# A change to a kernel

A Trainium2 kernel in Tile for eight cores. Each change is traced through the code before it is run; then its result is given, and at the end why.

## The inputs

From the reference program:

~~~python
kernel_name = 'mk_macaron_d1_jaxref_r8_60d043'
_drawn_inputs = setup_float32
def setup_float32(seed: int=0):
    np.random.seed(seed)
    _w = jnp.asarray
    def _L0_attn_setup():
        import jax, jax.numpy as jnp
        import numpy as np
        B, N, DIM = (2, 256, 256)
        HEADS, DIM_HEAD, GQA = (16, 64, 4)
        KV_HEADS = HEADS // GQA
        DIM_INNER = HEADS * DIM_HEAD
        KV_INNER = KV_HEADS * DIM_HEAD
        THETA = 10000.0
        def _rotate_half(t):
            t1, t2 = jnp.split(t, 2, axis=-1)
            return jnp.concatenate([-t2, t1], axis=-1)
        key = jax.random.key(0)
        k1, k2, k3 = jax.random.split(key, 3)
        x = jax.random.normal(k1, (B, N, DIM), dtype=jnp.float32)
        gamma = jnp.ones((DIM,), dtype=jnp.float32)
        w_qkv = jax.random.normal(k2, (DIM, DIM_INNER + 2 * KV_INNER), dtype=jnp.float32) * DIM ** (-0.5)
        w_out = jax.random.normal(k3, (DIM_INNER, DIM), dtype=jnp.float32) * DIM_INNER ** (-0.5)
        return {'x': x, 'gamma': gamma, 'w_qkv': w_qkv, 'w_out': w_out}
    _L0_attn_in = _L0_attn_setup()
    def _L0_ffn_setup():
        import jax, jax.numpy as jnp
        import numpy as np
        DIM_IN = 256
        DIM_HIDDEN = 1024
        key = jax.random.key(0)
        k_x, k_g, k_u, k_d = jax.random.split(key, 4)
        s_in = 1.0 / np.sqrt(DIM_IN)
        s_hid = 1.0 / np.sqrt(DIM_HIDDEN)
        x = jax.random.normal(k_x, (4, 256, DIM_IN), dtype=jnp.float32)
        w_gate = jax.random.uniform(k_g, (DIM_HIDDEN, DIM_IN), jnp.float32, -s_in, s_in)
        w_up = jax.random.uniform(k_u, (DIM_HIDDEN, DIM_IN), jnp.float32, -s_in, s_in)
        w_down = jax.random.uniform(k_d, (DIM_IN, DIM_HIDDEN), jnp.float32, -s_hid, s_hid)
        return {'x': x, 'w_gate': w_gate, 'w_up': w_up, 'w_down': w_down}
    _L0_ffn_in = _L0_ffn_setup()
    _d = {'L0_attn_x': _L0_attn_in['x'], 'L0_attn_gamma': _L0_attn_in['gamma'], 'L0_attn_w_qkv': _L0_attn_in['w_qkv'], 'L0_attn_w_out': _L0_attn_in['w_out'], 'L0_ffn_w_gate': _L0_ffn_in['w_gate'], 'L0_ffn_w_up': _L0_ffn_in['w_up'], 'L0_ffn_w_down': _L0_ffn_in['w_down']}
    _x0 = _d['L0_attn_x']
    _d['L0_attn_x'] = jax.random.normal(jax.random.fold_in(jax.random.key(0), 1), (8, 256, 256), dtype=_x0.dtype)
    del _x0
    return _d
def setup_float32(seed=0):
    import zlib
    import numpy as np
    out = dict(_drawn_inputs(seed))
    spreads = {'L0_attn_gamma': (1.0, 0.2)}
    factors = {}
    for name, (base, spread) in spreads.items():
        noise = np.random.default_rng([zlib.crc32(name.encode()), seed]).standard_normal(out[name].shape)
        drawn = base * np.exp(spread * noise) if base else spread * noise
        out[name] = jnp.asarray(drawn.astype(out[name].dtype))
    for name, factor in factors.items():
        out[name] = (out[name] * factor).astype(out[name].dtype)
    return out
def setup_inputs():
    return {k: jnp.asarray(v).astype(jnp.bfloat16) for k, v in setup_float32(0).items()}
~~~

## The kernel

This version passes the check below.

~~~python
import itertools
import ml_dtypes
import numpy as np
from concourse import mybir
from concourse.libnrt import (
    PhysicalAddress,
    get_dma_mask_from_physical,
    logical_to_physical_core_id,
)
from concourse.masks import make_identity
BF = mybir.dt.bfloat16
F32 = mybir.dt.float32
ALU = mybir.AluOpType
ACT = mybir.ActivationFunctionType
ORDER = (
    "warm.PE.0 fill.PE bn10.V ra1.PE.1 ra0.PE.2 bn11.V Tu.PE.3 fill.PE ag10.V fill.PE ag11.V "
    "ve10.V fill.PE eTu.V fill.PE pw10.P Twg0a.PE.4 ve11.V pw11.P Twg0b.PE bu.P xn10.V T10.PE.5 "
    "ewg0.V Td.PE.6 eT10.A Twg1a.PE.7 eTd.A Twg1b.PE xn11.V gf00.PE.3 ewg1.V T11.PE.5 bd.P "
    "uf00.PE.4 sgf00.A gf01.PE.6 eT11.A hf00.V uf01.PE.0 sgf01.A gf10.PE.7 hf01.V dn10a.PE "
    "sgf10.A uf10.PE.3 dn10b.PE hf10.V wrk.A gf11.PE.5 bn20.V uf11.PE.4 sgf11.A ag20.V xg20.V "
    "pw20.P dn11a.PE tbE.A hf11.V rf20.P T20.PE.6 rh20.P eT20.V rb20.PE.0 dn11b.PE cs0.V x10.A "
    "k0.PE.7 bn21.V q00.PE.3 ag21.V ek0.A xg21.V pw21.P rp0.PE.5 v0.PE.4 eq00.A t20.V T21.PE.6 "
    "rf21.P q01.PE.0 rh21.P t10.V eT21.A qc00.P qs00.V x11.A rb21.PE.2 k1.PE.7 eq01.A kc0.V "
    "ks0.V q11.PE.3 cs1.V ev0.A qs01.V ek1.A S000.PE.61 qc01.V eq11.A t21.V q10.PE.0 x000.A "
    "t11.V qs11.V S010.PE.24 x010.A m00.P ks1.V kc1.V eq10.A v1.PE.7 qc11.V m01.P av00.PE.3 "
    "x020.A S111.PE.61 qc10.V qs10.P x030.A rc00.V ev1.V S110.PE.02 on00.V x131.A av01.PE.4 "
    "m03.V m02.P x130.A ot00.PE.7 S100.PE.31 rc01.V eo00.V x120.A m13.P on01.V av02.PE.2 x100.A "
    "av03.PE.7 pj00.PE rc02.V rc03.V S101.PE.40 on02.V x121.A on03.V x110.A ot01.PE.3 m12.P "
    "ot03.PE.2 x101.A ot02.PE.6 eo01.V av13.PE.7 eo03.V av12.PE.1 x111.A eo02.V m10.P rc13.V "
    "pj03.PE rc12.V tbS.A pj01.PE on13.V pj02.PE m11.P on12.V av10.PE.3 bn30.V ot12.PE.4 "
    "av11.PE.2 rc10.V ag30.V ot13.PE.6 on10.V x20.A rp1.PE.0 eo13.A ve30.V rc11.V ot10.PE.7 "
    "xm30.V pw30.P eo12.A pj13.PE on11.V eo10.A T30.PE.1 flag1.V rb30.PE.5 ot11.PE.3 et30.A "
    "pj10.PE eo11.V flagm.PE.6 pj12.PE eT30.V pj11.PE flag2.V gs00.PE.4 bn31.V gs01.PE.2 ag31.V "
    "x21.A ve31.V sgs00.A pw31.P xm31.V us00.PE.7 sgs01.A us01.PE.1 hs00.V T31.PE.3 rb31.PE.5 "
    "hs01.V et31.A dn30a.PE.6 eT31.V dn30b.PE yo0.V "
)
TAIL = (
    "gs10.PE.0 us10.PE.4 sgs10.A gs11.PE.2 hs10.V ubs11.PE.7 sgs11.A uas11.PE.3 dn31p.PE.1 "
    "has11.V hbs11.V dn31q.PE dn31r.PE yo1.V "
)
def input_shard_spec():
    eight = ("core_a", "core_b", "hbm")
    return {
        "L0_attn_x": (eight, None, None),
        "L0_ffn_w_up": (eight, None),
        "L0_ffn_w_down": (None, eight),
    }
def _consts():
    inv = 10000.0 ** (-(np.arange(0, 64, 2, dtype=np.float32) / 64))
    fr = inv[np.arange(128) % 32][:, None] * np.arange(256, dtype=np.float32)[None, :]
    mask = (np.arange(128)[:, None] <= np.arange(128)[None, :]).astype(np.float32)
    return np.concatenate([np.cos(fr), np.sin(fr), mask], axis=1).astype(ml_dtypes.bfloat16)
def kernel(tc, ins, outs):
    nc = tc.nc
    x_d = ins["L0_attn_x"]
    out = outs[0]
    cst_d = nc.inline_tensor(_consts(), name="rope_consts")
    S2 = range(2)
    with (
        tc.sbuf_pool(name="w", bufs=1) as wp,
        tc.psum_pool(name="ps", bufs=1) as pp,
    ):
        def sb(shape, name, dt=BF):
            return wp.tile(shape, dt, name=name)
        def sb2(shape, name, dt=BF):
            return [sb(shape, f"{name}{s}", dt) for s in S2]
        banks = []
        turn = itertools.cycle(range(8))
        def bank(shape, name, dt=F32):
            k = banks.pop(0) if banks else next(turn)
            return pp.tile(shape, dt, name=name, tag=f"b{k}", bufs=1)
        xin = sb([128, 2, 256], "xin")
        wg = sb([128, 8, 256], "wg")
        wu = sb([128, 256], "wu")
        wd = sb([128, 2, 128], "wd")
        uT = sb([128, 2, 128], "uT")
        dT = sb([128, 256], "dT")
        wqkv = sb([128, 2, 1536], "wqkv")
        wo = sb([128, 8, 256], "wo")
        cst = sb([128, 640], "cst")
        gam = sb([128, 256], "gam")
        wgT = sb([128, 2, 1024], "wgT")
        wuT = sb([128, 8, 256], "wuT")
        wdT = sb([128, 8, 256], "wdT")
        wrk = sb([128, 2, 4, 64], "wrk")
        ident = sb([128, 128], "ident")
        ident2 = sb([128, 128], "ident2")
        mhalf = sb([128, 1], "mhalf", F32)
        V = sb([128, 2, 4, 65], "V")
        warm = sb([128, 512], "warm")
        trig2 = cst[:, 0:512].rearrange("p (k t) -> p k t", k=2)
        mask = cst[:, 512:640]
        RMAX = (4 * 1e-5 / 2.56e26) ** -0.5
        wg_d = ins["L0_ffn_w_gate"][:, :].rearrange("(t p) d -> p t d", p=128)
        wo_d = ins["L0_attn_w_out"][:, :].rearrange("(i s kv d) c -> s i d kv c", i=2, s=2, kv=4, d=64)
        gam_d = ins["L0_attn_gamma"][:].unsqueeze(0).to_broadcast([128, 256])
        wqkv_d = ins["L0_attn_w_qkv"][:, :].rearrange("(c p) h -> p c h", p=128)
        nc.sync.dma_start(out=xin[:], in_=x_d[0].rearrange("(s p) d -> p s d", p=128))
        nc.scalar.dma_start(out=wu[:], in_=ins["L0_ffn_w_up"][:, :])
        nc.sync.dma_start(out=wg[:, 0:4, :], in_=wg_d[:, 0:4, :])
        nc.sync.dma_start(out=wg[:, 4:8, :], in_=wg_d[:, 4:8, :])
        nc.sync.dma_start(
            out=wd[:], in_=ins["L0_ffn_w_down"][:, :].rearrange("(c p) h -> p c h", p=128)
        )
        nc.sync.dma_start(out=gam[:], in_=gam_d)
        nc.scalar.preload_act_table(ACT.Silu)
        def later_loads(after):
            loads = [
                nc.sync.dma_start(out=wqkv[:, :, 1024:1536], in_=wqkv_d[:, :, 1024:1536]),
                nc.sync.dma_start(out=cst[:], in_=cst_d[:, :]),
                nc.sync.dma_start(out=wqkv[:, :, 0:1024], in_=wqkv_d[:, :, 0:1024]),
            ]
            for s in S2:
                for i in S2:
                    loads.append(nc.sync.dma_start(
                        out=wo[s * 64 : s * 64 + 64, :, :].rearrange("d (kv i) c -> i d kv c", i=2)[i],
                        in_=wo_d[s, i],
                    ))
            for ld in loads:
                tc.add_manual_dep(
                    ld.ins, after.ins.name,
                    mybir.DependencyInfo(mybir.DependencyClass.Sync, mybir.DependencyReason.DATA),
                    reason="behind the broadcasts")
        NEAR, FAR = range(1, 4), range(4, 8)
        gat = [[sb([128, len(g), 256], f"gat{s}{k}") for k, g in enumerate((NEAR, FAR))] for s in S2]
        landing = [wuT[:], wdT[:]] + [g[:] for p in gat for g in p]
        yo = sb2([128, 256], "yo")
        x1 = sb2([128, 256], "x1")
        x2 = sb2([128, 256], "x2", F32)
        xT1 = sb2([128, 2, 128], "xT1")
        xT2 = sb2([128, 2, 128], "xT2")
        xT3 = sb2([128, 2, 128], "xT3")
        xTc = sb2([128, 2, 128], "xTc")
        rw = sb2([128, 1], "rw", F32)
        rh = {f"{n}{s}": sb([128, 1], f"rh{n}{s}") for n in "23" for s in S2}
        csr = sb2([128, 2, 128], "csr")
        h1 = sb2([128, 8, 128], "h1")
        h2 = sb2([128, 8, 128], "h2")
        qb = sb2([128, 8, 128], "qb")
        kb = sb2([128, 4, 128], "kb")
        qc = sb2([128, 8, 128], "qc")
        qs = sb2([128, 8, 128], "qs")
        kc = sb2([128, 2, 128], "kc")
        ks = sb2([128, 2, 128], "ks")
        t1 = sb2([128, 4, 128], "t1")
        t2 = sb2([128, 4, 128], "t2")
        oT = sb2([128, 8, 128], "oT")
        stt = {f"{n}{s}": sb([128, 6], f"st{n}{s}", F32) for n in "123" for s in S2}
        mvt = {f"{n}{s}": sb([128, 2], f"mv{n}{s}", F32) for n in "123" for s in S2}
        vet = {f"{n}{s}": sb([128, 1], f"ve{n}{s}", F32) for n in "123" for s in S2}
        rst = {f"{n}{s}": sb([128, 1], f"rs{n}{s}", F32) for n in "123" for s in S2}
        xnt = {f"{n}{s}": sb([128, 256], f"xn{n}{s}") for n in "123" for s in S2}
        B = {}
        Pt = {}
        on = {}
        rcall = sb([128, 2, 16], "rcall", F32)
        def copy(e, dst, src):
            return (nc.vector.tensor_copy if e == "V" else nc.scalar.copy)(dst, src)
        def mul(o, a, b, e="V"):
            (nc.gpsimd if e == "P" else nc.vector).tensor_tensor(out=o, in0=a, in1=b, op=ALU.mult)
        def trig(t, s, n):
            return csr[s][:, t, :].unsqueeze(1).to_broadcast([128, n, 128])
        STEP = {}
        SPLIT = ("s11",)
        def step(name, fn):
            STEP[name] = fn
        def f_warm(e):
            B["warm"] = w = bank([128, 512], "warmps")
            for _ in range(4):
                nc.tensor.matmul(w[:], lhsT=warm[:, 0:128], rhs=warm[:], start=True, stop=True)
        step("warm", f_warm)
        step("fill", lambda e: nc.tensor.matmul(
            B["warm"][:, 0:128], lhsT=warm[:, 0:128], rhs=warm[:, 0:128], start=True, stop=True))
        def mk_share(k, src, own, every, sem):
            def tr(e):
                B["T" + k] = tp = bank([128, 256], "T" + k, BF)
                for c in S2:
                    nc.tensor.transpose(tp[:, c * 128 : c * 128 + 128], src[c], ident[:])
            def ev(e):
                i = copy(e, own, B["T" + k][:])
                if k == "d":
                    later_loads(i)
            def send(e):
                inc = cc.remote_dma_broadcast_einops(
                    every[:], own, remote_sem=cc.sems[sem], repeat="R p f -> S p R f")
                cc.wait_inc(cc.sems[sem], inc, acquire=[every[:]])
            step("T" + k, tr)
            step("eT" + k, ev)
            step("b" + k, send)
        mk_share("u", [wu[:, 0:128], wu[:, 128:256]], uT[:].rearrange("p c q -> p (c q)"), wuT, 4)
        mk_share("d", [wd[:, 0, :], wd[:, 1, :]], dT[:], wdT, 5)
        def ln_src(n, s):
            return xin[:, s, :] if n == "1" else B[f"y{1 if n == '2' else 2}{s}"][:]
        def mk_ln(n, s):
            i = f"{n}{s}"
            src = lambda: ln_src(n, s)
            st, mv, ve, rs, xn = stt[i], mvt[i], vet[i], rst[i], xnt[i]
            dst = {"1": xT1, "2": xT2, "3": xTc}[n][s]
            step("bn" + i, lambda e: nc.vector.bn_stats(out=st[:], in_=src()))
            step("ag" + i, lambda e: nc.vector.bn_aggr(out=mv[:], in_=st[:]))
            if n != "2":
                step("ve" + i, lambda e: nc.vector.tensor_scalar_add(ve[:], mv[:, 1:2], 1e-5))
            if n == "1":
                step("xn" + i, lambda e: nc.vector.tensor_scalar(
                    out=xn[:], in0=src(), scalar1=mv[:, 0:1], scalar2=rs[:, 0:1],
                    op0=ALU.subtract, op1=ALU.mult))
            if n == "2":
                step("xg" + i, lambda e: nc.vector.scalar_tensor_tensor(
                    out=xn[:], in0=src(), scalar=mv[:, 0:1], in1=gam[:],
                    op0=ALU.subtract, op1=ALU.mult))
                step("rf" + i, lambda e: nc.gpsimd.tensor_scalar_min(rs[:], rw[s][:], RMAX))
                step("rh" + i, lambda e: nc.gpsimd.tensor_scalar_min(rh[i][:], rw[s][:], RMAX))
            if n == "3":
                step("xm" + i, lambda e: nc.vector.tensor_scalar(
                    out=xn[:], in0=x2[s][:], scalar1=mv[:, 0:1], scalar2=None, op0=ALU.subtract))
            pw_out = {"1": lambda: rs, "2": lambda: rw[s], "3": lambda: rh[i]}[n]()
            pw_in = mv[:, 1:2] if n == "2" else ve[:]
            step("pw" + i, lambda e: nc.gpsimd.tensor_tensor(
                out=pw_out[:], in0=pw_in, in1=mhalf[:], op=ALU.pow))
            def tr(e):
                B["T" + i] = tp = bank([128, 2, 128], "T" + i, BF)
                for c in S2:
                    nc.tensor.transpose(tp[:, c, :], xn[:, c * 128 : c * 128 + 128], ident[:])
            def rb(e):
                B["rb" + i] = bank([128, 128], "rb" + i)
                nc.tensor.matmul(
                    B["rb" + i][:], lhsT=rh[i][:, 0:1].to_broadcast([128, 128]), rhs=ident[:],
                    start=True, stop=True)
            step("T" + i, tr)
            step(("et" if n == "3" else "eT") + i, lambda e: copy(e, dst[:], B["T" + i][:]))
            if n != "1":
                step("rb" + i, rb)
            if n == "2":
                step(f"cs{s}", lambda e: nc.vector.tensor_tensor(
                    out=csr[s][:], in0=trig2[:, :, s * 128 : s * 128 + 128],
                    in1=B["rb" + i][:].unsqueeze(1).to_broadcast([128, 2, 128]), op=ALU.mult))
            if n == "3":
                step("eT" + i, lambda e: nc.vector.tensor_tensor(
                    out=xT3[s][:], in0=xTc[s][:], in1=B["rb" + i][:].unsqueeze(1).to_broadcast([128, 2, 128]),
                    op=ALU.mult))
        for n in "123":
            for s in S2:
                mk_ln(n, s)
        def mk_wgu(k, w, wT, half):
            i = f"w{k}{half}"
            def tr(tiles):
                def f(e):
                    if tiles[0] == 0:
                        B[i] = bank([128, 2, 4, 128], i, BF)
                    for c in S2:
                        for t in tiles:
                            nc.tensor.transpose(
                                B[i][:, c, t, :], w[:, half * 4 + t, c * 128 : c * 128 + 128], ident[:])
                return f
            step("T" + i + "a", tr((0, 1)))
            step("T" + i + "b", tr((2, 3)))
            step("e" + i, lambda e: copy(
                e, wT[:, :, half * 512 : half * 512 + 512],
                B[i][:].rearrange("p c t q -> p c (t q)")))
        for half in S2:
            mk_wgu("g", wg, wgT, half)
        w_g = lambda t, c: wgT[:, c, t * 128 : t * 128 + 128]
        w_u = lambda t, c: wuT[:, t, c * 128 : c * 128 + 128]
        def mk_up(nm, s, xT, h, j):
            i = f"{nm}{s}{j}"
            sg = sb([128, 4, 128], "sg" + i)
            def proj(k, w, a0, n):
                def f(e):
                    B[k + i] = p = bank([128, n, 128], k + i)
                    for a in range(n):
                        t = j * 4 + a0 + a
                        for c in S2:
                            nc.tensor.matmul(
                                p[:, a, :], lhsT=w(t, c), rhs=xT[:, c, :],
                                start=(c == 0), stop=(c == 1))
                return f
            def prod(k, a0, n):
                return lambda e: mul(
                    h[:, j * 4 + a0 : j * 4 + a0 + n, :], B[k + i][:], sg[:, a0 : a0 + n, :])
            step("g" + i, proj("g", w_g, 0, 4))
            step("sg" + i, lambda e: nc.scalar.activation(out=sg[:], in_=B["g" + i][:], func=ACT.Silu))
            if i in SPLIT:
                for k, a0 in (("ua", 0), ("ub", 2)):
                    step(k + i, proj(k, w_u, a0, 2))
                    step("h" + k[1] + i, prod(k, a0, 2))
            else:
                step("u" + i, proj("u", w_u, 0, 4))
                step("h" + i, prod("u", 0, 4))
        for s in S2:
            for j in S2:
                mk_up("f", s, xT1[s], h1[s], j)
                mk_up("s", s, xT3[s], h2[s], j)
        def down(y, h, half, first):
            for t in range(half * 4, half * 4 + 4):
                nc.tensor.matmul(y, lhsT=h[:, t, :], rhs=wdT[:, t, :], start=(first and t == 0), stop=(t == 7))
        def mk_down(s):
            def a3(e):
                B[f"y3{s}"] = bank([128, 256], f"y3{s}")
                down(B[f"y3{s}"][:], h2[s], 0, True)
            def part(tiles):
                def f(e):
                    if tiles[0] == 0:
                        B["y31"] = bank([128, 256], "y31")
                    for t in tiles:
                        nc.tensor.matmul(
                            B["y31"][:], lhsT=h2[1][:, t, :], rhs=wdT[:, t, :], start=(t == 0), stop=(t == 7))
                return f
            if s == 1:
                for k, tiles in (("p", (0, 1, 2, 3)), ("q", (4, 5)), ("r", (6, 7))):
                    step("dn31" + k, part(tiles))
            step(f"dn1{s}a", lambda e: down(B[f"y1{s}"][:], h1[s], 0, False))
            step(f"dn1{s}b", lambda e: down(B[f"y1{s}"][:], h1[s], 1, False))
            if s == 0:
                step("dn30a", a3)
                step("dn30b", lambda e: down(B["y30"][:], h2[0], 1, True))
            step(f"yo{s}", lambda e: nc.vector.scalar_tensor_tensor(
                out=yo[s][:], in0=B[f"y3{s}"][:], scalar=0.5, in1=x2[s][:], op0=ALU.mult, op1=ALU.add))
            step(f"x1{s}", lambda e: nc.scalar.activation(
                out=x1[s][:], in_=B[f"y1{s}"][:], func=ACT.Copy, scale=0.5))
            step(f"x2{s}", lambda e: nc.scalar.copy(x2[s][:], B[f"y2{s}"][:]))
        def f_wrk(e):
            wk = wqkv[:, :, 1024:1280].rearrange("p c (v h d) -> p c v h d", v=4, h=2)
            wr = wrk[:].rearrange("p c v (h d) -> p c v h d", h=2)
            if e == "A":
                nc.scalar.mul(wr[:, :, :, 0, :], wk[:, :, :, 1, :], -1.0)
                nc.scalar.copy(wr[:, :, :, 1, :], wk[:, :, :, 0, :])
            else:
                nc.gpsimd.tensor_scalar_mul(wr[:, :, :, 0, :], wk[:, :, :, 1, :], -1.0)
                nc.gpsimd.tensor_copy(wr[:, :, :, 1, :], wk[:, :, :, 0, :])
        step("wrk", f_wrk)
        def mk_qkv(s):
            def k_(e):
                B[f"k{s}"] = kp = bank([128, 4, 128], f"kp{s}")
                for i in range(4):
                    for c in S2:
                        if i < 2:
                            w = wqkv[:, c, 1024 + i * 128 : 1024 + i * 128 + 128]
                        else:
                            w = wrk[:, c, 2 * (i - 2) : 2 * (i - 2) + 2, :]
                        nc.tensor.matmul(
                            kp[:, i, :], lhsT=w, rhs=xT2[s][:, c, :], start=(c == 0), stop=(c == 1))
            def q_(hf):
                def f(e):
                    B[f"q{s}{hf}"] = qp = bank([128, 4, 128], f"qp{s}{hf}")
                    for i in range(4):
                        t = 2 * i + hf
                        for c in S2:
                            nc.tensor.matmul(
                                qp[:, i, :], lhsT=wqkv[:, c, t * 128 : t * 128 + 128],
                                rhs=xT2[s][:, c, :], start=(c == 0), stop=(c == 1))
                return f
            def v_(e):
                B[f"v{s}"] = vp = bank([128, 4, 64], f"vp{s}")
                for c in S2:
                    nc.tensor.matmul(
                        vp[:], lhsT=xT2[s][:, c, :], rhs=wqkv[:, c, 1280:1536],
                        start=(c == 0), stop=(c == 1))
            step(f"k{s}", k_)
            step(f"ek{s}", lambda e: copy(e, kb[s][:], B[f"k{s}"][:]))
            step(f"t1{s}", lambda e: mul(t1[s][:], kb[s][:], trig(0, s, 4)))
            step(f"t2{s}", lambda e: mul(t2[s][:], kb[s][:], trig(1, s, 4)))
            step(f"kc{s}", lambda e: nc.vector.tensor_tensor(
                out=kc[s][:], in0=t1[s][:, 0:2, :], in1=t2[s][:, 2:4, :], op=ALU.add))
            step(f"ks{s}", lambda e: nc.vector.tensor_tensor(
                out=ks[s][:], in0=t2[s][:, 0:2, :], in1=t1[s][:, 2:4, :], op=ALU.subtract))
            step(f"v{s}", v_)
            def ev(e):
                o, i_, sc = V[:, s, :, 0:64], B[f"v{s}"][:], rst[f"2{s}"][:, 0:1]
                if e == "V":
                    nc.vector.tensor_scalar_mul(o, i_, sc)
                else:
                    nc.scalar.activation(out=o, in_=i_, func=ACT.Copy, scale=sc)
            step(f"ev{s}", ev)
            for hf in S2:
                sl = slice(hf * 4, hf * 4 + 4)
                step(f"q{s}{hf}", q_(hf))
                step(f"eq{s}{hf}", lambda e, hf=hf, sl=sl: copy(e, qb[s][:, sl, :], B[f"q{s}{hf}"][:]))
                step(f"qc{s}{hf}", lambda e, sl=sl: mul(qc[s][:, sl, :], qb[s][:, sl, :], trig(0, s, 4), e))
                step(f"qs{s}{hf}", lambda e, sl=sl: mul(qs[s][:, sl, :], qb[s][:, sl, :], trig(1, s, 4), e))
        def STEP_score(s, u, kt, row_max=None):
                i = f"{s}{u}{kt}"
                sp = [bank([128, 4, 128], f"S{i}{r}") for r in S2]
                for n, (kk, qq) in enumerate(((kc, qc), (ks, qs))):
                    for r in S2:
                        rows = slice(r * 64, r * 64 + 64)
                        nc.tensor.matmul(
                            sp[r][:], lhsT=kk[kt][rows, u, :], rhs=qq[s][rows, 4 * u : 4 * u + 4, :],
                            start=(n == 0), stop=(n == 1 and row_max is None))
                for r in S2:
                    B[f"S{s}{2 * u + r}{kt}"] = sp[r]
                    if row_max is not None:
                        nc.tensor.matmul(
                            sp[r][:], lhsT=ones[0:16, :], rhs=row_max(2 * u + r), start=False, stop=True)
        def mk_score(s, u, kt):
            step(f"S{s}{u}{kt}", lambda e: STEP_score(s, u, kt))
        def mk_exp(s, kv, kt):
            i = f"{s}{kv}{kt}"
            p = Pt[s, kv, kt] = sb([128, 4, 128], "P" + i)
            step("x" + i, lambda e: nc.scalar.activation(
                out=p[:], in_=B["S" + i][:], func=ACT.Exp, scale=0.125))
            def m(e):
                if e == "P":
                    nc.gpsimd.affine_select(
                        out=p[:], in_=p[:], pattern=[[0, 4], [1, 128]], compare_op=ALU.is_ge,
                        fill=0.0, base=0, channel_multiplier=-1)
                else:
                    mul(p[:], p[:], mask.unsqueeze(1).to_broadcast([128, 4, 128]))
            if kt == s:
                step(f"m{s}{kv}", m)
        done = [0, 0]
        def mk_resid(s):
            def r1(e):
                B[f"y1{s}"] = y = bank([128, 256], f"y1{s}")
                nc.tensor.matmul(y[:], lhsT=ident2[:], rhs=xin[:, s, :], start=True, stop=False)
            def r2(e):
                B[f"y2{s}"] = y = bank([128, 256], f"y2{s}")
                nc.tensor.matmul(y[:], lhsT=ident[:], rhs=x1[s][:], start=True, stop=False)
            step(f"ra{s}", r1)
            step(f"rp{s}", r2)
        def mk_av(s, kv):
            i = f"{s}{kv}"
            rc = rcall[:, s, 4 * kv : 4 * kv + 4].unsqueeze(2)
            o = on[s, kv] = sb([128, 4, 64], "on" + i)
            def av(e):
                B["av" + i] = a = bank([128, 4, 65], "av" + i)
                for j in range(4):
                    for kt in range(s + 1):
                        nc.tensor.matmul(
                            a[:, j, :], lhsT=Pt[s, kv, kt][:, j, :], rhs=V[:, kt, kv, :],
                            start=(kt == 0), stop=(kt == s))
            def ot(e):
                B["ot" + i] = tp = bank([128, 2, 128], "ot" + i, BF)
                for j in S2:
                    nc.tensor.transpose(tp[:, j, :], o[:, 2 * j : 2 * j + 2, :], ident[:])
            def pj(e):
                done[s] += 1
                for t in (2 * kv, 2 * kv + 1):
                    nc.tensor.matmul(
                        B[f"y2{s}"][:], lhsT=oT[s][:, t, :], rhs=wo[:, t, :],
                        start=False, stop=(done[s] % 4 == 0 and t % 2 == 1))
            step("av" + i, av)
            step("rc" + i, lambda e: nc.vector.reciprocal(rc, B["av" + i][:, :, 64:65]))
            step("on" + i, lambda e: mul(o[:], B["av" + i][:, :, 0:64], rc.to_broadcast([128, 4, 64])))
            step("ot" + i, ot)
            step("eo" + i, lambda e: copy(e, oT[s][:, 2 * kv : 2 * kv + 2, :], B["ot" + i][:]))
            step("pj" + i, pj)
        for s in S2:
            mk_down(s)
            mk_resid(s)
            mk_qkv(s)
            for kt in range(s + 1):
                for u in S2:
                    mk_score(s, u, kt)
                for kv in range(4):
                    mk_exp(s, kv, kt)
            for kv in range(4):
                mk_av(s, kv)
        step("tbE", lambda e: nc.scalar.preload_act_table(ACT.Exp))
        step("tbS", lambda e: nc.scalar.preload_act_table(ACT.Silu))
        ones = sb([128, 128], "ones")
        fl1 = sb([128, 32], "fl1", F32)
        fl2 = sb([128, 32], "fl2")
        good = sb([1, 1], "good", mybir.dt.int32)
        def f_flag1(e):
            r = rcall[:].rearrange("p s h -> p (s h)")
            nc.vector.tensor_scalar(out=fl1[:], in0=r, scalar1=1e-25, scalar2=None, op0=ALU.is_ge)
            nc.vector.scalar_tensor_tensor(
                out=fl2[:], in0=r, scalar=1e25, in1=fl1[:], op0=ALU.is_le, op1=ALU.mult)
        def f_flagm(e):
            B["flag"] = bank([128, 32], "flag")
            nc.tensor.matmul(B["flag"][:], lhsT=ones[:], rhs=fl2[:], start=True, stop=True)
        def f_flag2(e):
            with nc.allow_low_precision("exact small counts"):
                nc.vector.tensor_reduce(out=good[:], in_=B["flag"][0:1, :], axis=mybir.AxisListType.X, op=ALU.add)
        step("flag1", f_flag1)
        step("flagm", f_flagm)
        step("flag2", f_flag2)
        def fallback():
            negm = sb([128, 128], "negm")
            nc.gpsimd.memset(negm[:], 0.0)
            nc.gpsimd.affine_select(
                out=negm[:], in_=negm[:], pattern=[[-1, 128]], compare_op=ALU.is_ge,
                fill=-3.0e38, base=0, channel_multiplier=1)
            mx = sb([128, 2, 2, 16], "mx", F32)
            mneg = sb([128, 2, 16], "mneg")
            mT = sb([16, 2, 128], "mT")
            mdiag = sb([16, 2, 16, 128], "mdiag")
            for s in S2:
                for kv in range(4):
                    u, r = kv // 2, kv % 2
                    rows = slice(r * 64, r * 64 + 64)
                    for kt in range(s + 1):
                        sp = bank([128, 4, 128], f"N{s}{kv}{kt}")
                        for i in range(4):
                            for n, (kk, qq) in enumerate(((kc, qc), (ks, qs))):
                                nc.tensor.matmul(
                                    sp[:, i, :], lhsT=qq[s][rows, 4 * u + i, :], rhs=kk[kt][rows, u, :],
                                    start=(n == 0), stop=(n == 1))
                        src = sp
                        if kt == s:
                            src = sb([128, 4, 128], f"msk{s}{kv}", F32)
                            nc.vector.tensor_tensor(
                                out=src[:], in0=sp[:], in1=negm[:].unsqueeze(1).to_broadcast([128, 4, 128]),
                                op=ALU.add)
                        nc.vector.tensor_reduce(
                            out=mx[:, s, kt, 4 * kv : 4 * kv + 4], in_=src[:],
                            axis=mybir.AxisListType.X, op=ALU.max)
                if s == 1:
                    nc.vector.tensor_tensor(out=mx[:, 1, 0, :], in0=mx[:, 1, 0, :], in1=mx[:, 1, 1, :], op=ALU.max)
                nc.vector.tensor_scalar_mul(mneg[:, s, :], mx[:, s, 0, :], -1.0)
                tp = bank([16, 128], f"mTp{s}", BF)
                nc.tensor.transpose(tp[:], mneg[:, s, :], ident[:])
                nc.vector.tensor_copy(mT[:, s, :], tp[:])
                mul(mdiag[:, s, :, :], mT[:, s, :].unsqueeze(1).to_broadcast([16, 16, 128]),
                    ident[0:16, 0:16].unsqueeze(2).to_broadcast([16, 16, 128]))
            for s in S2:
                for kt in range(s + 1):
                    for u in S2:
                        STEP_score(s, u, kt, lambda kv: mdiag[:, s, 4 * kv : 4 * kv + 4, :])
                        for kv in (2 * u, 2 * u + 1):
                            STEP[f"x{s}{kv}{kt}"]("A")
                            if kt == s:
                                STEP[f"m{s}{kv}"]("P")
                for kv in range(4):
                    for n, e in (("av", "PE"), ("rc", "V"), ("on", "V"), ("ot", "PE"), ("eo", "V"), ("pj", "PE")):
                        if n == "pj" and kv == 0:
                            STEP[f"rp{s}"]("PE")
                        STEP[f"{n}{s}{kv}"](e)
                for n, e in (("bn3", "V"), ("x2", "A"), ("ag3", "V"), ("ve3", "V"), ("pw3", "P"),
                             ("xm3", "V"), ("T3", "PE"), ("et3", "V"), ("rb3", "PE"), ("eT3", "V")):
                    STEP[f"{n}{s}"](e)
            nc.scalar.preload_act_table(ACT.Silu)
            for j in S2:
                for n, e in (("gs", "PE"), ("us", "PE"), ("sgs", "A"), ("hs", "V")):
                    STEP[f"{n}0{j}"](e)
            STEP["dn30a"]("PE")
            STEP["dn30b"]("PE")
            redo = sb([128, 256], "redo")
            nc.vector.scalar_tensor_tensor(
                out=redo[:], in0=B["y30"][:], scalar=0.5, in1=x2[0][:], op0=ALU.mult, op1=ALU.add)
            nc.gpsimd.tensor_copy(yo[0][:], redo[:])
        def run(order):
            for item in order.split():
                name, e, given = (item + ".").split(".")[:3]
                banks[:] = map(int, given)
                STEP[name](e)
            banks.clear()
        def guarded_tail():
            v = nc.values_load(good[0:1, 0:1], min_val=0, max_val=8192)
            with tc.If(v == 128 * 32) as ok:
                run(TAIL)
            with ok.Else():
                fallback()
                run(TAIL)
        with tc.collective(replica_groups=[list(range(8))], shared_outs=landing, sems=6) as cc:
            with tc.manual_schedule(
                engines={
                    mybir.EngineType.PE,
                    mybir.EngineType.Activation,
                    mybir.EngineType.DVE,
                    mybir.EngineType.Pool,
                }
            ):
                nc.vector.memset(warm[:], 0.0)
                make_identity(nc, ident[:])
                nc.gpsimd.memset(ident2[:], 0.0)
                nc.gpsimd.affine_select(
                    out=ident2[:], in_=ident2[:], compare_op=ALU.not_equal, fill=2.0, base=0,
                    pattern=[[-1, 128]], channel_multiplier=1)
                nc.gpsimd.memset(mhalf[:], -0.5)
                nc.gpsimd.memset(ones[:], 1.0)
                nc.gpsimd.memset(V[:, :, :, 64:65], 1.0)
                run(ORDER)
                guarded_tail()
            for arm in tc.SwitchCoreId([mybir.EngineType.Pool, mybir.EngineType.SP, mybir.EngineType.Activation], n=128):
                rank = arm.logical % 8
                root = arm.logical - rank
                phys = lambda lg: logical_to_physical_core_id(lg, arm.node_id_4, trn_type="TRN2")
                if rank:
                    dst = phys(root)
                    pa = PhysicalAddress.from_phys(dst, node_id=arm.node_id_4)
                    k = rank >= 4
                    for s in S2:
                        cc.remote_dma(
                            gat[s][k][:, rank - (4 if k else 1), :], yo[s][:], remote_sem=cc.sems[2 * s + k],
                            pid=pa.pnc, routing_id=pa.rid,
                            dma_engine_mask=get_dma_mask_from_physical(arm.pa.phys, dst),
                        )
                else:
                    cc.wait_entry_barrier(synchronizes=[g[:] for p in gat for g in p])
                    for s in S2:
                        rows = slice(s * 128, s * 128 + 128)
                        nc.scalar.dma_start(out=out[0, rows, :], in_=yo[s][:])
                        for k, g in enumerate((NEAR, FAR)):
                            inc = sum(
                                bin(get_dma_mask_from_physical(phys(root + r), phys(root))).count("1") for r in g
                            )
                            cc.wait_inc(cc.sems[2 * s + k], inc, acquire=[gat[s][k][:]])
                            nc.sync.dma_start(
                                out=out[g[0] : g[-1] + 1, rows, :].rearrange("b p d -> p b d"), in_=gat[s][k][:]
                            )
~~~

## The check

Each version is built for the chip and then run in the instruction-level simulator with its race detector on. The run must end, and the outputs must be finite and agree with the reference within bounds. A version can fail by a data race, a semaphore race, a deadlock, NaN or inf, wrong values, a read of memory that it has not written, or a refusal by the build. The simulator fills memory that was never written with NaN and refuses most reads of bytes that still belong to an earlier tile. Tile gives a tile its slot at its first write; tiles of one tag take their slots in the order in which the code first writes them, while other ready work may be reordered; a deadlock over slots is found when the kernel is built.

## Change 1, to the kernel above

~~~diff
--- before.py
+++ after.py
@@ -13,30 +13,31 @@
 ALU = mybir.AluOpType
 ACT = mybir.ActivationFunctionType
 ORDER = (
-    "warm.PE.0 fill.PE bn10.V ra1.PE.1 ra0.PE.2 bn11.V Tu.PE.3 fill.PE ag10.V fill.PE ag11.V "
+    "warm.PE.0 fill.PE bn10.V ra0.PE.1 ra1.PE.2 bn11.V Tu.PE.3 fill.PE ag10.V fill.PE ag11.V "
     "ve10.V fill.PE eTu.V fill.PE pw10.P Twg0a.PE.4 ve11.V pw11.P Twg0b.PE bu.P xn10.V T10.PE.5 "
     "ewg0.V Td.PE.6 eT10.A Twg1a.PE.7 eTd.A Twg1b.PE xn11.V gf00.PE.3 ewg1.V T11.PE.5 bd.P "
     "uf00.PE.4 sgf00.A gf01.PE.6 eT11.A hf00.V uf01.PE.0 sgf01.A gf10.PE.7 hf01.V dn10a.PE "
     "sgf10.A uf10.PE.3 dn10b.PE hf10.V wrk.A gf11.PE.5 bn20.V uf11.PE.4 sgf11.A ag20.V xg20.V "
-    "pw20.P dn11a.PE tbE.A hf11.V rf20.P T20.PE.6 rh20.P eT20.V rb20.PE.0 dn11b.PE cs0.V x10.A "
-    "k0.PE.7 bn21.V q00.PE.3 ag21.V ek0.A xg21.V pw21.P rp0.PE.5 v0.PE.4 eq00.A t20.V T21.PE.6 "
-    "rf21.P q01.PE.0 rh21.P t10.V eT21.A qc00.P qs00.V x11.A rb21.PE.2 k1.PE.7 eq01.A kc0.V "
-    "ks0.V q11.PE.3 cs1.V ev0.A qs01.V ek1.A S000.PE.61 qc01.V eq11.A t21.V q10.PE.0 x000.A "
-    "t11.V qs11.V S010.PE.24 x010.A m00.P ks1.V kc1.V eq10.A v1.PE.7 qc11.V m01.P av00.PE.3 "
-    "x020.A S111.PE.61 qc10.V qs10.P x030.A rc00.V ev1.V S110.PE.02 on00.V x131.A av01.PE.4 "
-    "m03.V m02.P x130.A ot00.PE.7 S100.PE.31 rc01.V eo00.V x120.A m13.P on01.V av02.PE.2 x100.A "
-    "av03.PE.7 pj00.PE rc02.V rc03.V S101.PE.40 on02.V x121.A on03.V x110.A ot01.PE.3 m12.P "
-    "ot03.PE.2 x101.A ot02.PE.6 eo01.V av13.PE.7 eo03.V av12.PE.1 x111.A eo02.V m10.P rc13.V "
-    "pj03.PE rc12.V tbS.A pj01.PE on13.V pj02.PE m11.P on12.V av10.PE.3 bn30.V ot12.PE.4 "
-    "av11.PE.2 rc10.V ag30.V ot13.PE.6 on10.V x20.A rp1.PE.0 eo13.A ve30.V rc11.V ot10.PE.7 "
-    "xm30.V pw30.P eo12.A pj13.PE on11.V eo10.A T30.PE.1 flag1.V rb30.PE.5 ot11.PE.3 et30.A "
-    "pj10.PE eo11.V flagm.PE.6 pj12.PE eT30.V pj11.PE flag2.V gs00.PE.4 bn31.V gs01.PE.2 ag31.V "
-    "x21.A ve31.V sgs00.A pw31.P xm31.V us00.PE.7 sgs01.A us01.PE.1 hs00.V T31.PE.3 rb31.PE.5 "
-    "hs01.V et31.A dn30a.PE.6 eT31.V dn30b.PE yo0.V "
+    "pw20.P dn11a.PE tbE.A hf11.V rh20.P T20.PE.6 rf20.P rb20.PE.0 eT20.V dn11b.PE cs0.V x10.A "
+    "k0.PE.7 bn21.V q01.PE.3 ag21.V ek0.A xg21.V pw21.P v0.PE.5 eq01.A rp0.PE.4 t10.V T21.PE.6 "
+    "rf21.P q00.PE.0 rh21.P t20.V eT21.A qc01.P qs01.V x11.A rb21.PE.1 q10.PE.7 eq00.A kc0.V "
+    "ks0.V k1.PE.3 cs1.V eq10.A qc00.V S010.PE.62 qs00.V ek1.A qc10.P qs10.V S000.PE.01 x030.A "
+    "t21.V t11.V q11.PE.7 x020.A m03.P ev0.V x010.A v1.PE.3 kc1.V m02.P S100.PE.26 eq11.V x000.A "
+    "m01.P ks1.V av03.PE.5 ev1.A qs11.V av02.PE.1 S101.PE.70 x110.A m00.P qc11.V x100.A rc03.V "
+    "rc02.V S110.PE.36 on03.V x111.A on02.V av00.PE.2 av01.PE.5 x101.A S111.PE.10 rc00.V m11.P "
+    "rc01.V on00.V x130.A on01.V m10.P ot02.PE.7 x121.A ot00.PE.2 av11.PE.6 eo02.V eo00.V "
+    "ot01.PE.5 x131.A av10.PE.7 rc11.V m12.P eo01.V ot03.PE.1 x120.A on11.V pj02.PE m13.P "
+    "pj01.PE eo03.V tbS.A rc10.V pj00.PE on10.V pj03.PE av13.PE.2 bn30.V ot10.PE.0 av12.PE.5 "
+    "rc13.V ag30.V ot11.PE.6 x20.A on13.V rp1.PE.3 eo11.A ve30.V rc12.V ot13.PE.1 xm30.V pw30.P "
+    "pj11.PE on12.V eo13.A T30.PE.7 eo10.V rb30.PE.4 ot12.PE.2 et30.A flag1.V pj13.PE eo12.A "
+    "pj10.PE eT30.V flagm.PE.6 pj12.PE flag2.V gs00.PE.1 bn31.V us00.PE.5 ag31.V x21.A ve31.V "
+    "sgs00.A us01.PE.0 pw31.P xm31.V hs00.V T31.PE.7 rb31.PE.2 gs01.PE.4 et31.A dn30a.PE.6 "
+    "eT31.V sgs01.A gs10.PE.3 hs01.V ubs10.PE.1 sgs10.A uas10.PE.5 gs11.PE.7 hbs10.V dn30b.PE "
+    "has10.V sgs11.A uas11.PE.2 yo0.V dn31p.PE.4 ubs11.PE.0 has11.V dn31q.PE hbs11.V ucs11.PE.3 "
+    "dn31r.PE hcs11.V dn31s.PE dn31t.PE "
 )
 TAIL = (
-    "gs10.PE.0 us10.PE.4 sgs10.A gs11.PE.2 hs10.V ubs11.PE.7 sgs11.A uas11.PE.3 dn31p.PE.1 "
-    "has11.V hbs11.V dn31q.PE dn31r.PE yo1.V "
+    "yo1.V "
 )
 def input_shard_spec():
     eight = ("core_a", "core_b", "hbm")
@@ -66,8 +67,9 @@
             return [sb(shape, f"{name}{s}", dt) for s in S2]
         banks = []
         turn = itertools.cycle(range(8))
+        held = set()
         def bank(shape, name, dt=F32):
-            k = banks.pop(0) if banks else next(turn)
+            k = banks.pop(0) if banks else next(t for t in turn if t not in held)
             return pp.tile(shape, dt, name=name, tag=f"b{k}", bufs=1)
         xin = sb([128, 2, 256], "xin")
         wg = sb([128, 8, 256], "wg")
@@ -161,7 +163,7 @@
         def trig(t, s, n):
             return csr[s][:, t, :].unsqueeze(1).to_broadcast([128, n, 128])
         STEP = {}
-        SPLIT = ("s11",)
+        SPLIT = {"s10": (2, 2), "s11": (2, 1, 1)}
         def step(name, fn):
             STEP[name] = fn
         def f_warm(e):
@@ -280,9 +282,11 @@
             step("g" + i, proj("g", w_g, 0, 4))
             step("sg" + i, lambda e: nc.scalar.activation(out=sg[:], in_=B["g" + i][:], func=ACT.Silu))
             if i in SPLIT:
-                for k, a0 in (("ua", 0), ("ub", 2)):
-                    step(k + i, proj(k, w_u, a0, 2))
-                    step("h" + k[1] + i, prod(k, a0, 2))
+                a0 = 0
+                for k, n in zip("abc", SPLIT[i]):
+                    step("u" + k + i, proj("u" + k, w_u, a0, n))
+                    step("h" + k + i, prod("u" + k, a0, n))
+                    a0 += n
             else:
                 step("u" + i, proj("u", w_u, 0, 4))
                 step("h" + i, prod("u", 0, 4))
@@ -299,14 +303,15 @@
                 down(B[f"y3{s}"][:], h2[s], 0, True)
             def part(tiles):
                 def f(e):
-                    if tiles[0] == 0:
+                    if tiles[0] == 0 and not held:
+                        held.add(banks[0])
                         B["y31"] = bank([128, 256], "y31")
                     for t in tiles:
                         nc.tensor.matmul(
                             B["y31"][:], lhsT=h2[1][:, t, :], rhs=wdT[:, t, :], start=(t == 0), stop=(t == 7))
                 return f
             if s == 1:
-                for k, tiles in (("p", (0, 1, 2, 3)), ("q", (4, 5)), ("r", (6, 7))):
+                for k, tiles in (("p", (0, 1)), ("q", (2, 3)), ("r", (4, 5)), ("s", (6,)), ("t", (7,))):
                     step("dn31" + k, part(tiles))
             step(f"dn1{s}a", lambda e: down(B[f"y1{s}"][:], h1[s], 0, False))
             step(f"dn1{s}b", lambda e: down(B[f"y1{s}"][:], h1[s], 1, False))
@@ -530,11 +535,10 @@
                              ("xm3", "V"), ("T3", "PE"), ("et3", "V"), ("rb3", "PE"), ("eT3", "V")):
                     STEP[f"{n}{s}"](e)
             nc.scalar.preload_act_table(ACT.Silu)
-            for j in S2:
-                for n, e in (("gs", "PE"), ("us", "PE"), ("sgs", "A"), ("hs", "V")):
-                    STEP[f"{n}0{j}"](e)
-            STEP["dn30a"]("PE")
-            STEP["dn30b"]("PE")
+            again = "gs00.PE us00.PE sgs00.A hs00.V gs01.PE us01.PE sgs01.A hs01.V dn30a.PE dn30b.PE "
+            again += "gs10.PE sgs10.A uas10.PE has10.V ubs10.PE hbs10.V gs11.PE sgs11.A uas11.PE has11.V "
+            again += "ubs11.PE hbs11.V ucs11.PE hcs11.V dn31p.PE dn31q.PE dn31r.PE dn31s.PE dn31t.PE"
+            run(again)
             redo = sb([128, 256], "redo")
             nc.vector.scalar_tensor_tensor(
                 out=redo[:], in0=B["y30"][:], scalar=0.5, in1=x2[0][:], op0=ALU.mult, op1=ALU.add)
~~~

### Trace

1. Hunks in order.
 - `ORDER`: `ra0`/`ra1` swap to banks 1/2. From `rh20.P` onward, attention and the second FFN are reordered with new digits. Most of the old `TAIL` moves in, ending `dn31s.PE dn31t.PE`.
 - `TAIL`: only `yo1.V` remains.
 - `held = set()`; an undirected `bank()` now takes the next `turn` value outside `held`. This touches tags b0..b7, bufs=1.
 - `SPLIT`: s10 becomes (2, 2) and s11 becomes (2, 1, 1), with new steps `uas10`, `ubs10`, `ucs11` and their `h` partners.
 - `part`: y31 is allocated once and its bank put in `held`. Parts are tiles (0,1), (2,3), (4,5), (6), (7).
 - `fallback`: the loop over gs0/us0 is replaced by `run(again)`, which also rebuilds s10, s11 and y31 before `redo`.

2. First part of `ORDER`. warm takes b0, y10 b1, y11 b2, Tu b3, wg0 b4, T10 b5, Td b6, wg1 b7. gf00 reuses b3 after `eTu`, T11 b5 after `eT10`, uf00 b4 after `ewg0`, uf01 b0 after the last fill. T20 takes b6 after `sgf01`, rb20 b0 after `hf01`, k0 b7 after `sgf10`, q01 b3 after `hf10`. `rh20.P` precedes `rb20.PE`. Every earlier occupant has its last reader written before reuse.

3. Attention for s=0. v0 takes b5 after `sgf11`, and y20 (`rp0.PE.4`) takes b4 after `hf11`. rb21 takes b1: y10 is last read by `x10.A`, already issued. `S010.PE.62` puts S020 in b6 (T21, read by `eT21`) and S030 in b2 (y11, read by `bn21`, `xg21`, `x11`). It needs `qq[0][:, 4:8]`, written by `qc01` and `qs01`, both earlier. `S000.PE.01` uses b0 after `eq00` and b1 after `cs1`, and needs `qc00`, `qs00`: earlier. Closed.

4. Middle trip, s=1. S100 takes b2/b6 after `x030`, `x020`. S101 takes b7/b0 after `eq11`, `x000`, with `kc1` and `ks1` written. S110 takes b3/b6 after `ev1`, `x110`. S111 takes b1/b0 after `on02`, `x111`. av11 takes b6 after `x130`, av10 b7 after `eo02`, av13 b2 after `eo00`, av12 b5 after `eo01`, rp1 b3 after `x120`. Each av follows its m step and ev. Does any exp follow the Silu preload? `x120.A` is the last of twelve exps and stands before `tbS.A`. Closed.

5. End of `ORDER`. T30 takes b7 after `on10`, rb30 b4 after `bn30` and `x20`, flag b6 after `eo11`, gs00 b1 after `eo13`, us00 b5 after `on12`, us01 b0 after `eo10`, gs01 b4 after `eT30`. y30 takes b6 after `flag2`, and gs10 b3 after `bn31` and `x21`. ubs10 takes b1, uas10 b5, gs11 b7, uas11 b2, y31 b4 after `sgs01`, ubs11 b0 after `hs01`, ucs11 b3 after `sgs10`. All are free by then. The flag matmul sees all eight rc writes, since `rc12.V` precedes `flag1.V`.

6. Is any h2[1] tile read before it is written? For s10, `has10` writes tiles 0,1 before `dn31p`, and `hbs10` writes 2,3 before `dn31q`. For s11 (j=1), a covers 4,5, b covers 6 and c covers 7. `has11` precedes `dn31r`, `hbs11` precedes `dn31s`, `hcs11` precedes `dn31t`. `start` holds only at t=0 and `stop` only at t=7. The rule that the first matmul of a group carries the clearing flag, from the Trainium skill's "PSUM — Partial Sum Buffer", is kept. In b4 nothing else starts inside the group. The main path closes.

7. y31 across the `If`. During `run(ORDER)`, `dn31p.PE.4` sets banks to [4], `held.add(banks[0])` gives {4}, and `bank` pops 4. In the fallback `held` is non-empty, so no second tile is made and `banks[0]` is not indexed on an empty list. `start=(t == 0)` restarts the sum in the same tile. `yo1.V` reads it in either arm. With 4 in `held`, no fallback tile lands on it. Closed.

8. How many slots rotate in the fallback? Every bank step in `ORDER` carries digits, so `turn` is first used there. The filter drops 4, giving 0,1,2,3,5,6,7 with period 7. The calls before `again` are: s=0 maxima 4 plus mT 1; s=1 maxima 8 plus mT 1, making 14. Second pass, s=0: scores 4, av and ot 8, y20 1, T3 and rb3 2, so 15. Second pass, s=1: 8+8+1+2 = 19. Total 48.

9. Does y20 or y21 survive seven slots? After `rp` come ot or av calls for kv 1..3, six in all; the seventh is T3. Its program position is after `bn3` and `x2`, the last readers of y2. That reuse closes. Score tiles are read by their exps before seven more calls pass.

10. Calls in `again`: gs00 is 49, us00 50, gs01 51, us01 52, and `dn30a` allocates y30 as 53. Index 52 mod 7 = 3, so y30 is in b3. Then gs10 54 (b5), uas10 55 (b6), ubs10 56 (b7), gs11 57 (b0), uas11 58 (b1), ubs11 59 (b2), ucs11 60. Index 59 mod 7 = 3, so ucs11 is also b3. dn31p..t add no call.

11. Is y30 finished when ucs11 is first written? Its last matmul is in `dn30b`, but its reader is `in0=B["y30"][:]` in the `redo` instruction, written after `run(again)` returns. The `yo0.V` of `ORDER` read the earlier y30 tile, not this one. With `bufs=1` on tag b3, ucs11's first write needs y30's release, hence `redo`.

12. Could `redo` go first? It is a DVE instruction written after `hcs11.V`, also DVE, and `hcs11` reads ucs11. `guarded_tail()` runs inside `tc.manual_schedule` with PE and DVE listed, which by its name keeps those engines in written order; its implementation is not printed. In that order ucs11 on PE waits for redo, redo stands behind hcs11, and hcs11 waits for ucs11. That is a closed cycle. It lies in the Else arm, but slots are assigned while building, so a run that never takes the arm still meets it.

13. Did the old text have this shape? There `dn30b` was followed directly by `redo`, with no bank call between, so the seven calls and the missing eighth bank are both new. Were eight banks rotating, ucs11 would take the seventh bank after y30 without meeting it; holding b4 is what closes the ring.

14. Weighing: the main order and values trace clean, and the y31 carry-over is sound. The one fault is y30 and ucs11 sharing b3 in the fallback. It is certain if DVE keeps the written order, and avoidable only if the scheduler may lift `redo` ahead of `hcs11`. The forecast is a slot deadlock found at build.

Verdict before the run: it deadlocks (chance of passing: 12 in 100).

### Result

The version deadlocked.

~~~text
concourse.bass_interp.DeadlockException: Deadlock detected!
Tile ucs11_1335 (needed by I-1336, InstMatmult from kernel.py::275) is waiting for a slot of tag 'b3' of pool 'ps' (bufs=1); all of that tag's slots are held by y30_1284.
If the tiles on a line above must be live at the same time, raise bufs= for their tag or give some of them another tag.
Core 0, ins I-1337, InstMatmult from kernel.py::275 deadlocked waiting for instruction I-1336, InstMatmult from kernel.py::275 to start in instruction I-1337
Core 0, ins I-1338, InstTensorTensor from kernel.py::162 deadlocked waiting for instruction I-1337, InstMatmult from kernel.py::275 to complete in instruction I-1338
Core 0, ins I-1339, InstMatmult from kernel.py::310 deadlocked waiting for instruction I-1337, InstMatmult from kernel.py::275 to start in instruction I-1339
Core 0, ins I-1340, InstMatmult from kernel.py::310 deadlocked waiting for instruction I-1339, InstMatmult from kernel.py::310 to start in instruction I-1340
Core 0, ins I-1341, InstMatmult from kernel.py::310 deadlocked waiting for instruction I-1340, InstMatmult from kernel.py::310 to start in instruction I-1341
Core 0, ins I-1346, InstMatmult from kernel.py::310 deadlocked waiting for instruction I-1338, InstTensorTensor from /op
~~~

## Trying a fix

Steps 10 to 12 found it: ucs11_1335 wants b3, held by y30_1284 until `redo`. I-1336 and I-1337 are ucs11 matmuls, I-1338 is `hcs11`, and `redo` stands behind it. The message is cut before `redo`. The repair writes y30's reader directly after `dn30b`, before ucs11.

~~~diff
--- before.py
+++ after.py
@@ -537,6 +537,4 @@
             nc.scalar.preload_act_table(ACT.Silu)
             again = "gs00.PE us00.PE sgs00.A hs00.V gs01.PE us01.PE sgs01.A hs01.V dn30a.PE dn30b.PE "
-            again += "gs10.PE sgs10.A uas10.PE has10.V ubs10.PE hbs10.V gs11.PE sgs11.A uas11.PE has11.V "
-            again += "ubs11.PE hbs11.V ucs11.PE hcs11.V dn31p.PE dn31q.PE dn31r.PE dn31s.PE dn31t.PE"
             run(again)
             redo = sb([128, 256], "redo")
@@ -544,4 +542,7 @@
                 out=redo[:], in0=B["y30"][:], scalar=0.5, in1=x2[0][:], op0=ALU.mult, op1=ALU.add)
             nc.gpsimd.tensor_copy(yo[0][:], redo[:])
+            again = "gs10.PE sgs10.A uas10.PE has10.V ubs10.PE hbs10.V gs11.PE sgs11.A uas11.PE has11.V "
+            again += "ubs11.PE hbs11.V ucs11.PE hcs11.V dn31p.PE dn31q.PE dn31r.PE dn31s.PE dn31t.PE"
+            run(again)
         def run(order):
             for item in order.split():
~~~

On DVE `redo` now follows `hs01` and precedes `has10`. It waits only for `dn30b`, so y30 frees b3 before ucs11, call 60, needs it. Bank calls keep their order and count, and no tile is added. The other fallback tiles have readers written before their bank's next use. The remaining risk is a fault that the deadlock hid, above all in y31's reuse across the two arms or in the new main order. Chance of passing: 88 in 100.

The patched version passed the check.

The patched version passes, so the slot deadlock is gone and the build orders both arms; it was not run on a chip. The patch cures the fault. It moves `redo` and its copy, and gives up no part of the change: in PE's written order the `gs10` matmuls already stood behind `dn30b`. `redo` also reads `x2[0]`, for which `xm30`, earlier on DVE, has already waited. Which arm the run took is not printed.

## Why change 1 failed

Tile frees a slot only after the last access of the tile in it, and a reader that its engine keeps behind an instruction which needs the slot's next tile can never free it. The holder and the tag come from the message. The link through `redo` lies outside its printed part, and the patched version, which only moves `redo` and its copy, bears it out. Before the change no `bank` call stood between `dn30b` and `redo`.

On a chip. The build stops while the instructions are being ordered, so no program exists and nothing reaches a chip.

The trace in hindsight. The forecast was right, and for the right cause. Steps 10 to 12 decided it, and their counts hold when recounted. Step 12 rested on a guess, that `tc.manual_schedule` keeps DVE in written order, since its code is not printed. The deadlock supports that reading and answers step 14's doubt: `redo` was not lifted ahead. No second fault showed. The pass of the patched version supports the findings of steps 2 to 7 on the main path and, as far as the build's ordering goes, on the `y31` carry-over; how the fallback arm behaves at run time is not shown by either run.

To carry over. When a rarely taken arm draws single-buffered PSUM banks from a rotation, and a change adds calls or withholds a bank, count the calls between each tile's allocation and its last written reader. While the count is below the number of banks still rotating, no later tile takes the bank before that reader is written. Where it is not, check that the reader does not stand, by data or by an engine's order, behind an instruction that needs the later tile.
